# A change to a kernel

A Trainium2 kernel in raw Bass. Each change is traced through the code before it is run; then its result is given, and at the end why.

## The inputs

From the reference program:

~~~python
kernel_name = 'mk_metaformer_d2_conv_nhwc256_r4_c0e1d2'
~~~

The reference program's inputs, by name, type and shape:

~~~text
x: float32 [32, 16, 16, 64]
L0_conv_w1: float32 [3, 3, 64, 64]
L0_conv_b1: float32 [64]
L0_conv_w2: float32 [3, 3, 64, 64]
L0_conv_b2: float32 [64]
L0_ffn_router_w: float32 [8, 64]
L0_ffn_w1: float32 [8, 64, 64]
L0_ffn_b1: float32 [8, 64]
L0_ffn_w2: float32 [8, 64, 64]
L0_ffn_b2: float32 [8, 64]
L1_conv_Wd: float32 [8, 64, 64]
L1_conv_Wc: float32 [64, 512]
L1_conv_bc: float32 [64]
L1_ffn_Wr: float32 [64, 8]
L1_ffn_br: float32 [8]
L1_ffn_W1: float32 [8, 64, 64]
L1_ffn_b1: float32 [8, 64]
L1_ffn_g1: float32 [8, 64]
L1_ffn_be1: float32 [8, 64]
L1_ffn_m1: float32 [8, 64]
L1_ffn_v1: float32 [8, 64]
L1_ffn_W2: float32 [8, 64, 64]
L1_ffn_b2: float32 [8, 64]
L1_ffn_g2: float32 [8, 64]
L1_ffn_be2: float32 [8, 64]
L1_ffn_m2: float32 [8, 64]
L1_ffn_v2: float32 [8, 64]
L1_ffn_Wo: float32 [8, 64, 64]
L1_ffn_bo: float32 [8, 64]
~~~

## The kernel

This version passes the check below. Parts that the changes do not touch are left out, as marked.

~~~python
from contextlib import ExitStack
import concourse.bass as bass
from concourse import mybir
ALU = mybir.AluOpType
ACT = mybir.ActivationFunctionType
AX = mybir.AxisListType
F32 = mybir.dt.float32
F32R = mybir.dt.float32r
P = 128
B, H, W, C = 32, 16, 16, 64
E = 8
T = 4
NP = B // 2
KP = E // 2
# ... lines 15 to 17 left out
NG = 4
GP = NP // NG
# ... lines 20 to 23 left out
EPS_C, EPS_T, EPS_BN = 1e-6, 1e-5, 1e-3
ROUNDS = 3
DIRECTIONS = [(0, -1), (1, -1), (1, 0), (1, 1), (0, 1), (-1, 1), (-1, 0), (-1, -1)]
VECS = ["L0_ffn_b1", "L1_ffn_b1", "L1_ffn_g1", "L1_ffn_be1", "L1_ffn_m1", "L1_ffn_v1",
        "L1_ffn_b2", "L1_ffn_g2", "L1_ffn_be2", "L1_ffn_m2", "L1_ffn_v2"]
ROW = {name: KP * n for n, name in enumerate(VECS)}
ROW_GB1 = KP * len(VECS)
ROW_GB2 = ROW_GB1 + 1
ROW_BC = ROW_GB1 + 2
ROW_ROUTER = ROW_GB1 + 4
NROWS = ROW_ROUTER + E
def wait(eng, sem, value):
    if isinstance(value, int) and value <= 0:
        return
    eng.wait_ge(sem, value)
def rep(ap, axis, n):
    shape = list(ap.shape)
    shape[axis] = n
    return ap.broadcast_to(shape)
def metaformer_kernel(nc, a, out):
    ctx = ExitStack()
    with ctx:
        def sb(name, shape, dt=F32):
            return ctx.enter_context(nc.sbuf_tensor(name, shape, dt))
# ... lines 48 to 51 left out
        bank = [ctx.enter_context(nc.psum_tensor(f"bank{i}", [P, 512], F32)) for i in range(8)]
        x = sb("x", [P, NP, T * C])
        xn = sb("xn", [P, NP, T * C])
# ... lines 55 to 61 stand in the diff
        sel_f = sb("sel_f", [P, KP, P])
        sel = sb("sel", [P, KP, P], F32R)
        rank = sb("rank", [P, E])
        neg_half = sb("neg_half", [P, 16])
        pos_half = sb("pos_half", [P, 16])
# ... lines 67 to 75 stand in the diff
        b2rows = sb("b2rows", [P, C])
        router = sb("router", [P, 2, E], F32R)
        wd = sb("wd", [P, 4, C])
        wc = sb("wc", [C, 8, C])
        wdT = sb("wdT", [C, 8, 2, C])
        wcT = sb("wcT", [C, 8, C])
        vconv = sb("vconv", [P, 8, 2, C], F32R)
        f1f = sb("f1f", [P, E * C])
        f1s = sb("f1s", [P, 2, E * C], F32R)
        f2 = sb("f2", [P, KP, P])
# ... lines 86 to 89 left out
        bn1 = sb("bn1", [P, 2, KP])
        bn2 = sb("bn2", [P, 3, KP])
        bn_t = sb("bn_t", [P, 4, KP])
# ... lines 93 to 101 left out
        sumsq = sb("sumsq", [P, NP])
        xT = sb("xT", [P, 2, GP * P])
# ... lines 104 to 119 stand in the diff
        hl = sb("hl", [P, T2, 2, C], F32R)
# ... lines 121 to 130 left out
        cw = sb("cw", [P, T2, E])
# ... lines 132 to 148 stand in the diff
        S = sem
        x_in = [S(f"x_in{g}") for g in range(NG)]
# ... lines 151 to 164 stand in the diff
            S("m_" + n) for n in ("X", "xs", "L", "route", "C", "cs", "cb", "z", "act", "sc", "l2", "y", "yT", "yo", "res"))
        c_st, c_mv, c_ve, c_rs, c_xc, c_xn, c_hi, c_lo, c_X, c_xp, c_cv, c_cvs, c_bk, c_r1, c_r2 = (
            S("c_" + n) for n in ("st", "mv", "ve", "rs", "xc", "xn", "hi", "lo", "X", "xp", "cv", "cvs", "bk", "r1", "r2"))
# ... lines 168 to 172 left out
        x_dram = a["x"].rearrange("b h w c -> (b h w c)").rearrange("(i p n) -> p i n", p=P, n=T * C)
        o_dram = out.rearrange("b h w c -> (b h w c)").rearrange("(i p n) -> p i n", p=P, n=T * C)
        def blk(t, b):
# ... lines 176 to 191 stand in the diff
            for half in range(2):
                s = slice(C * half, C * (half + 1))
                sp.dma_start(vec_rows[ROW_GB1:ROW_GB1 + 1, s], a["L0_conv_b1"].rearrange("(a c) -> a c", a=1)).then_inc(w_vec, 16)
                sp.dma_start(vec_rows[ROW_GB2:ROW_GB2 + 1, s], a["L0_conv_b2"].rearrange("(a c) -> a c", a=1)).then_inc(w_vec, 16)
                sp.dma_start(vec_rows[ROW_ROUTER:NROWS, s], a["L0_ffn_router_w"]).then_inc(w_vec, 16)
# ... lines 197 to 210 left out
            sp.dma_start(wr[:, :], a["L1_ffn_Wr"]).then_inc(w_ffn, 16)
            sp.dma_start(br[:, :], rep(a["L1_ffn_br"].rearrange("(a e) -> a e", a=1), 0, P)).then_inc(w_ffn, 16)
            for b in range(NB):
                for q in range(2):
                    sp.wait_ge(f_res, 2 * b + q + 1)
# ... lines 216 to 222 stand in the diff
            g.memset(neg_half[:, :], -0.5).then_inc(consts, 1)
            g.memset(pos_half[:, :], 0.5).then_inc(consts, 1)
# ... lines 225 to 238 stand in the diff
            g.memset(same_img[:, :], 0.0).then_inc(consts, 1)
            for e in range(E):
                g.memset(rank[:, e:e + 1], float(E - e)).then_inc(consts, 1)
            pool.wait_ge(consts, 18)
            g.memset(same_img[0:C, 0:C], 1.0).then_inc(consts, 1)
            pool.wait_ge(consts, 19)
            g.memset(same_img[C:P, C:P], 1.0).then_inc(consts, 1)
            pool.wait_ge(consts, 20)
            def fill(tile, value, base, pattern):
# ... lines 248 to 256 stand in the diff
                    n += 1
            for base in (0, -E):
# ... lines 259 to 265 stand in the diff
                g.tensor_scalar(veps[:, :], mv2[:, gr % 2, :, 1], EPS_C, None, ALU.add).then_inc(a_veps, 1)
# ... lines 267 to 270 left out
            for gr in range(NG):
# ... lines 272 to 275 left out
                wait(pool, a_sqj, GP * (gr - 1))
                g.tensor_tensor(xcc[gr % 2][:, :, :], xn[:, GP * gr:GP * (gr + 1), :],
# ... lines 278 to 286 stand in the diff
                g.tensor_scalar(veps[:, 0:T2], mv[:, 0:T2, 1], eps, None, ALU.add).then_inc(s_ve, 1)
# ... lines 288 to 320 left out
            for g_ in range(2, NM + 1):
# ... lines 322 to 324 left out
                if g_ - 1 >= LAG:
                    wait(pool, d_acc, g_ - 1 - LAG)
                    g.tensor_tensor(fsum[:, :, :], fsum[:, :, :], xnc[:, (g_ - 1) % 2, T2:2 * T2], ALU.add).then_inc(d_acc, 1)
            pool.wait_ge(r_dve, R_CTAB)
            for b in range(NB):
                ct = rep(ctab[:, :].rearrange("p (o n) -> p o n", o=1), 1, 2)
                g.tensor_tensor(x[:, 2 * b:2 * b + 2, :], x[:, 2 * b:2 * b + 2, :], ct, ALU.add).then_inc(r_add, 1)
# ... lines 332 to 344 stand in the diff
                last.then_inc(s_st, 1)
                dve.wait_ge(s_st, b + 1)
                for t in range(n):
                    last = v.bn_aggr(mv[:, t, :], stats[:, t, :])
# ... lines 349 to 355 stand in the diff
                wait(dve, a_mv, gr)
# ... lines 357 to 370 left out
            def tok_mult(gr):
# ... lines 372 to 380 left out
                v.tensor_scalar(rmean[:, gr % 2, :], rsum[:, :], 1.0 / M, None, ALU.mult).then_inc(a_rmean, 1)
            def cov(gr):
                dve.wait_ge(a_trace, gr + 1)
                gs = slice(GP * gr, GP * (gr + 1))
                v.reciprocal(rtrace[:, gs], bank[6][:, gs]).then_inc(a_rtr, 1)
# ... lines 386 to 406 stand in the diff
            tok_mult(0)
# ... lines 408 to 412 left out
            tok_stats(3)
# ... lines 414 to 501 stand in the diff
                src = blk(x, b)
                token_stats(b, lambda t: src[:, t, :], T2, m_st, m_mv)
                dve.wait_ge(m_mv, b + 1)
                v.tensor_tensor(xc[:, :, :], src, over(mv[:, 0:T2, 0], T2), ALU.subtract).then_inc(m_xc, 1)
# ... lines 506 to 514 left out
            def route(b, part=None):
# ... lines 516 to 518 left out
                def step(ins):
# ... lines 520 to 613 left out
            def mix_stats(g_):
# ... lines 615 to 621 left out
                for b, s0 in mix_parts(g_):
                    src = blk(x, b)
# ... lines 624 to 704 left out
            for b in range(NB):
                for n in range(8):
# ... lines 707 to 711 left out
                    v.scalar_tensor_tensor(out=scaled[:, n % 2, :], in0=bank[2 + n % 2][:, :], scalar=bn2[:, 2, k:k + 1],
                                           in1=wspread[:, k, :], op0=ALU.max, op1=ALU.mult).then_inc(f_h2, 1)
# ... lines 714 to 716 left out
            ffn_add(NB - 1, 1)
# ... lines 718 to 723 stand in the diff
                    if gr or i:
                        act_e.wait_ge(a_sqj, GP * gr + i)
                    last = s.activation(sqj[:, :], xcc[gr % 2][:, i, :], ACT.Square, accum_out=sumsq[:, GP * gr + i:GP * gr + i + 1])
                    last.then_inc(a_sqj, 1)
                for c in range(2):
# ... lines 729 to 744 stand in the diff
            def evac_x(b, q):
                act_e.wait_ge(m_X, 2 * b + q + 1)
                s.activation(xs[:, b % 2, CH * q:CH * (q + 1)], bank[6 + q][:, :], ACT.Copy).then_inc(m_xs, 1)
            def hi(b, u, s_xn, s_hi, free):
                act_e.wait_ge(s_xn, b + 1)
# ... lines 750 to 804 left out
            def mix_pad(b, q):
# ... lines 806 to 808 left out
                src = bank[6 + q][:, :].rearrange("p (t i r w) -> p i r w t", t=T, i=2, r=H)
# ... lines 810 to 839 left out
            def evac_f(b, q):
                act_e.wait_ge(f_l3, KP * (2 * b + q + 1))
                wait(act_e, f_yo, 2 * b + q - 1)
                s.activation(yTs[:, q, :], bank[4 + q][:, 0:2 * P], ACT.Copy).then_inc(f_yT, 1)
            for b in range(NB):
                for n in range(8):
                    N, k = 8 * b + n, n % KP
# ... lines 847 to 853 stand in the diff
                        evac_f(b - 1, 1)
                    if n == 6:
                        evac_f(b, 0)
            evac_f(NB - 1, 1)
# ... lines 858 to 871 stand in the diff
                for c in range(2):
                    for i in range(GP):
# ... lines 874 to 880 left out
                wait(pe, a_A, gr - 1)
                for i in range(GP):
                    cs_ = slice(P * i, P * (i + 1))
                    for c in range(2):
# ... lines 885 to 968 stand in the diff
                    last = t.transpose(bank[6 + q][:, P * j:P * (j + 1)],
                                       hl[:, T * q + j, :, :].rearrange("p s c -> p (s c)").bitcast(F32), ident[:, :])
# ... lines 971 to 1007 left out
            def back(yt, s_yT, s_yo, b, q):
                pe.wait_ge(s_yT, 2 * b + q + 1)
                o = bank[4 + q][:, 2 * P:4 * P].rearrange("p (h j c) -> p j h c", h=2, j=2)
# ... lines 1011 to 1028 stand in the diff
                moe_c(b, 0)
                moe_c(b, 1)
# ... lines 1031 to 1063 left out
            def mix_conv(b, q):
# ... lines 1065 to 1067 left out
                for d, (dx, dy) in enumerate(DIRECTIONS):
                    src = xp[:, 2 * q:2 * q + 2, 1 - dy:1 - dy + H, 1 - dx:1 - dx + W]
# ... lines 1070 to 1111 left out
            last.then_inc(r_pe, 1)
            pe.wait_ge(r_dve, R_W)
# ... lines 1114 to 1120 stand in the diff
            last.then_inc(r_pe, 1)
            pe.wait_ge(r_dve, R_U8)
# ... lines 1123 to 1125 left out
            for k in range(KP):
                for j in range(T):
                    src = wrep[:, j, 2 * k:2 * k + 2, :].rearrange("p e c -> p (e c)")
# ... lines 1129 to 1140 left out
            def ffn2(N):
                b, n = divmod(N, 8)
                k = n % KP
                pe.wait_ge(f_h1, N + 1)
# ... lines 1145 to 1151 stand in the diff
                q, k = n // KP, n % KP
# ... lines 1153 to 1199 left out
~~~

## The check

Each version is built for the chip and then run in the instruction-level simulator with its race detector on. The run must end, and the outputs must be finite and agree with the reference within bounds. A version can fail by a data race, a semaphore race, a deadlock, NaN or inf, wrong values, a read of memory that it has not written, or a refusal by the build. The simulator fills memory that was never written with NaN and refuses most reads of bytes that still belong to an earlier tile. The race detector takes semaphore waits and drains, with what follows from them, as order. Queue order serves between TensorE's matmuls and transposes, except in the row-tile case below; on another engine it does not order a compute instruction's write after an earlier compute instruction's read, whatever the distance. It also counts as data races, when nothing orders them, two engines on one PSUM bank and 32-partition quadrant, reads included; two matmuls from different row tiles of one tiling mode into one bank and quadrant; and two Pool instructions in which different Q7 cores both read or both write the same 16 partitions, the cores being counted from each operand's start partition. A wait on an engine's compute instruction covers its earlier compute instructions. Most reads of SBUF or PSUM bytes last written under another tensor's name are refused, padding included.

## Change 1, to the kernel above

~~~diff
--- before.py
+++ after.py
@@ -55,7 +55,7 @@
         gate = sb("gate", [P, NP, C])
         xs_ffn = sb("xs_ffn", [P, NB, T2 * P], F32R)
         ident = sb("ident", [P, P])
-        ident15 = sb("ident15", [P, P])
+        two_ident15 = sb("two_ident15", [P, C])
         same_img = sb("same_img", [P, P])
         two_ident = sb("two_ident", [P, C])
         half_mean = sb("half_mean", [P, P])
@@ -67,9 +67,9 @@
         eps_vec = sb("eps_vec", [P, 2 * T2])
         vec_rows = sb("vec_rows", [NROWS, P])
         cols = sb("cols", [P, NROWS])
-        gw1 = sb("gw1", [P, P])
-        gw2 = sb("gw2", [P, P])
-        half_gb2 = sb("half_gb2", [P, 1])
+        gw1 = sb("gw1", [C, C])
+        gw2 = sb("gw2", [C, C])
+        half_gb2 = sb("half_gb2", [C, 1])
         w1f = sb("w1f", [P, E * C])
         w1s = sb("w1s", [P, 2, E * C], F32R)
         w2 = sb("w2", [P, KP, C])
@@ -104,16 +104,17 @@
         rtrace = sb("rtrace", [P, NP])
         trm = sb("trm", [P, NP])
         root = sb("root", [P, NP])
-        Am = sb("Am", [P, NP, P])
-        Ym = sb("Ym", [P, NP, P])
-        Zm = sb("Zm", [P, NP, P])
-        Tm = sb("Tm", [P, NP, P])
-        A15 = Tm
+        Ac = sb("Ac", [P, NP, C])
+        YZ = sb("YZ", [P, NP, 2, C])
+        Zd = sb("Zd", [P, NP, P])
+        Td = sb("Td", [P, NP, P])
         u_sum = sb("u_sum", [P, NP])
-        zu = sb("zu", [P, NP])
-        ycol = sb("ycol", [P, 3, NP])
-        g1 = sb("g1", [P, NP])
-        g2 = sb("g2", [P, 2, NP])
+        u_own = sb("u_own", [P, NP, 2])
+        z_own = sb("z_own", [P, NP, 2])
+        yv = sb("yv", [C, 4, NP, 2])
+        g1 = sb("g1", [C, NP * 2])
+        g2 = sb("g2", [C, NP, 2])
+        gsig = sb("gsig", [P, NP])
         gspread = sb("gspread", [P, NP, C])
         xc = sb("xc", [P, T2, C])
         xnb = sb("xnb", [P, 2, T2, C])
@@ -132,17 +133,17 @@
         chl = sb("chl", [P, T2, P // E, E], F32R)
         xp = sb("xp", [P, 4, PADH, PADW], F32R)
         cvs = sb("cvs", [P, 2, CH])
-        xcn = Zm[:, 0:NP // 2, :].rearrange("p i (u c) -> p (i u) c", c=C)
-        xnc = Ym[:, :, :].rearrange("p (v i) (t c) -> p v (i t) c", v=2, c=C)
+        xcn = Zd[:, 0:NP // 2, :].rearrange("p i (u c) -> p (i u) c", c=C)
+        xnc = YZ[:, :, :, :].rearrange("p (v i) t c -> p v (i t) c", v=2)
         hlc = xn[:, :, :].bitcast(F32R).rearrange("p (v i) (t s c) -> p v (i t) s c", v=2, t=2, s=2)
         fsum = sb("fsum", [P, T2, C])
-        feat = Tm[:, 8:10, :].rearrange("p i (u c) -> p (i u) c", u=2)
-        featT = Tm[0:C, 0:4, :].rearrange("p i n -> p (i n)")
+        feat = Td[:, 8:10, :].rearrange("p i (u c) -> p (i u) c", u=2)
+        featT = Td[0:C, 0:4, :].rearrange("p i n -> p (i n)")
         fl = sb("fl", [P, 4, T, E])
         fm = sb("fm", [P, 4, T])
-        wtT = Tm[0:E, 4:8, :].rearrange("p i n -> p (i n)")
-        wrep = Zm[:, :, :].rearrange("p (t e) (u c) -> p t (e u) c", t=T, u=2)
-        wspread = Am[:, :, :].rearrange("p (k i) n -> p k (i n)", k=KP)
+        wtT = Td[0:E, 4:8, :].rearrange("p i n -> p (i n)")
+        wrep = Zd[:, :, :].rearrange("p (t e) (u c) -> p t (e u) c", t=T, u=2)
+        wspread = YZ[:, :, :, :].rearrange("p (k i) t c -> p k (i t c)", k=KP)
         b2sel = sb("b2sel", [P, KP, E])
         u8 = sb("u8", [E, C])
         ctab = sb("ctab", [P, T * C])
@@ -151,14 +152,14 @@
         w_gate, w_moe, w_conv, w_ffn, w_vec = S("w_gate"), S("w_moe"), S("w_conv"), S("w_ffn"), S("w_vec")
         consts, consts_v, zeroed = S("consts"), S("consts_v"), S("zeroed")
         vecs_ready, cols_ready = S("vecs_ready"), S("cols_ready")
-        w_split = S("w_split")
+        w_hi, w_lo, f2_scaled, b2_sel, diag_zero = (S(n) for n in ("w_hi", "w_lo", "f2_scaled", "b2_sel", "diag_zero"))
         bn_step, bn_pow, s2_spread = S("bn_step"), S("bn_pow"), S("s2_spread")
         conv_wT, conv_wTs, conv_v, conv_vs = S("conv_wT"), S("conv_wTs"), S("conv_v"), S("conv_vs")
         a_stats, a_mv, a_veps, a_rstd, a_xc, a_xn = (S(n) for n in ("a_stats", "a_mv", "a_veps", "a_rstd", "a_xc", "a_xn"))
         a_rsum, a_rmean, a_xcc, a_sq, a_xT, a_xTs, a_gram = (S(n) for n in ("a_rsum", "a_rmean", "a_xcc", "a_sq", "a_xT", "a_xTs", "a_gram"))
-        a_trace, a_rtr, a_trm, a_root, a_A, a_A15, a_Z0, a_P0, a_Y0 = (S(n) for n in ("a_trace", "a_rtr", "a_trm", "a_root", "a_A", "a_A15", "a_Z0", "a_P0", "a_Y0"))
-        n_P, n_T, n_YZ, n_Y, n_Z = (S(n) for n in ("n_P", "n_T", "n_YZ", "n_Y", "n_Z"))
-        a_u, a_zu, a_zus, a_w, a_y = (S(n) for n in ("a_u", "a_zu", "a_zus", "a_w", "a_y"))
+        a_trace, a_rtr, a_trm, a_root, a_A, a_Z0, a_Zd, a_P0, a_Y0 = (S(n) for n in ("a_trace", "a_rtr", "a_trm", "a_root", "a_A", "a_Z0", "a_Zd", "a_P0", "a_Y0"))
+        n_P, n_T, n_YZ, n_C, n_Z = (S(n) for n in ("n_P", "n_T", "n_YZ", "n_C", "n_Z"))
+        a_us, a_u, a_zu, a_zus, a_w, a_yi, a_y = (S(n) for n in ("a_us", "a_u", "a_zu", "a_zus", "a_w", "a_yi", "a_y"))
         g_c1, g_r1, g_c2, g_s, g_sp, g_G, g_done = (S(n) for n in ("g_c1", "g_r1", "g_c2", "g_s", "g_sp", "g_G", "g_done"))
         m_gx, m_x1, m_st, m_mv, m_ve, m_rs, m_xc, m_xn, m_hi, m_lo, m_xr = (S("m_" + n) for n in ("gx", "x1", "st", "mv", "ve", "rs", "xc", "xn", "hi", "lo", "xr"))
         m_X, m_xs, m_L, m_route, m_C, m_cs, m_cb, m_z, m_act, m_sc, m_l2, m_y, m_yT, m_yo, m_res = (
@@ -176,16 +177,18 @@
             return t[:, bass.ds(2 * b, 2), :].rearrange("p i (t c) -> p (i t) c", c=C)
         def slots(g):
             return slice(0 if g < NB else T2, T2 if g < LAG else 2 * T2)
+        def halves(j):
+            return slice(C * j, C * (j + 1))
+        def on_diag(t, gr, j):
+            return t[halves(j), GP * gr:GP * (gr + 1), halves(j)]
         block = ctx.enter_context(nc.Block())
         @block.sync
         def _(sp):
             for g in range(NG):
                 sp.dma_start(x[:, GP * g:GP * (g + 1), :], x_dram[:, GP * g:GP * (g + 1), :]).then_inc(x_in[g], 16)
-            sp.wait_ge(zeroed, 7)
-            for half in range(2):
-                s = slice(C * half, C * (half + 1))
-                sp.dma_start(gw1[s, s], a["L0_conv_w1"][1, 1]).then_inc(w_gate, 16)
-                sp.dma_start(gw2[s, s], a["L0_conv_w2"][1, 1]).then_inc(w_gate, 16)
+            sp.dma_start(gw1[:, :], a["L0_conv_w1"][1, 1]).then_inc(w_gate, 16)
+            sp.dma_start(gw2[:, :], a["L0_conv_w2"][1, 1]).then_inc(w_gate, 16)
+            sp.wait_ge(zeroed, 3)
             for name in VECS:
                 sp.dma_start(vec_rows[ROW[name]:ROW[name] + KP, :],
                              a[name].rearrange("(k two) h -> k (two h)", two=2)).then_inc(w_vec, 16)
@@ -216,7 +219,7 @@
                     sp.dma_start(o_dram[:, 2 * b + q:2 * b + q + 1, :], x[:, 2 * b + q:2 * b + q + 1, :]).then_inc(stored, 16)
             sp.wait_ge(stored, 16 * NP)
         R_FEAT, R_FEATT, R_LOG, R_MAX, R_SUB, R_SUM, R_REC, R_W, R_WREP, R_WT, R_U8, R_CTAB, R_WS = range(1, 14)
-        W_GATE, W_VEC, W_MOE, W_CONV, W_FFN = 64, 16 * (len(VECS) + 7), 96, 48, 16 * 9
+        W_GATE, W_VEC, W_MOE, W_CONV, W_FFN = 32, 16 * (len(VECS) + 7), 96, 48, 16 * 9
         @block.gpsimd
         def _(pool):
             g = nc.gpsimd
@@ -225,14 +228,10 @@
             g.memset(eps_vec[:, 0:T2], EPS_C).then_inc(consts, 1)
             g.memset(eps_vec[:, T2:2 * T2], EPS_T).then_inc(consts, 1)
             g.memset(vec_rows[:, :], 0.0).then_inc(zeroed, 1)
-            g.memset(gw1[:, :], 0.0).then_inc(zeroed, 1)
-            g.memset(gw2[:, :], 0.0).then_inc(zeroed, 1)
             g.memset(b2rows[:, :], 0.0).then_inc(zeroed, 1)
             g.memset(f2[:, :, :], 0.0).then_inc(zeroed, 1)
-            g.memset(fsum[:, :, :], 0.0).then_inc(zeroed, 1)
-            g.memset(b2sel[:, :, :], 0.0).then_inc(zeroed, 1)
             g.memset(ident[:, :], 0.0).then_inc(consts, 1)
-            g.memset(ident15[:, :], 0.0).then_inc(consts, 1)
+            g.memset(two_ident15[:, :], 0.0).then_inc(consts, 1)
             g.memset(two_ident[:, :], 0.0).then_inc(consts, 1)
             g.memset(half_mean[:, :], 0.0).then_inc(consts, 1)
             g.memset(sel_f[:, :, :], 0.0).then_inc(consts, 1)
@@ -248,9 +247,8 @@
                 return g.affine_select(out=tile, in_=tile, compare_op=ALU.not_equal, fill=value, base=base,
                                        pattern=pattern, channel_multiplier=1)
             fill(ident[:, :], 1.0, 0, [[-1, P]]).then_inc(consts, 1)
-            fill(ident15[:, :], 1.5, 0, [[-1, P]]).then_inc(consts, 1)
-            n = 22
-            for tile, value, step in ((two_ident, 1.0, (0, -C)), (half_mean, 1.0 / B, (0, -C, C))):
+            n = 21
+            for tile, value, step in ((two_ident, 1.0, (0, -C)), (two_ident15, 1.5, (0, -C)), (half_mean, 1.0 / B, (0, -C, C))):
                 for base in step:
                     pool.wait_ge(consts, n)
                     fill(tile[:, :], value, base, [[-1, tile.shape[1]]]).then_inc(consts, 1)
@@ -259,7 +257,7 @@
                 pool.wait_ge(consts, n)
                 fill(sel_f[:, :, :].rearrange("p k (u h) -> p k u h", u=2), 1.0, base, [[-2, KP], [-1, 2], [0, C]]).then_inc(consts, 1)
                 n += 1
-            pool.wait_ge(zeroed, 7)
+            pool.wait_ge(zeroed, 3)
             def tok_rstd(gr):
                 pool.wait_ge(a_mv, gr + 1)
                 wait(pool, a_rstd, gr)
@@ -278,9 +276,33 @@
                                 rep(rmean[:, gr % 2, :].rearrange("p (n o) -> p n o", o=1), 2, M), ALU.subtract).then_inc(a_xcc, 1)
             pool.wait_ge(a_trm, 1)
             g.tensor_tensor(root[:, :], trm[:, :], pos_half[:, :], ALU.pow).then_inc(a_root, 1)
+            g.memset(xp[:, :, :, :].bitcast(F32), 0.0).then_inc(consts_v, 1)
+            g.memset(chl[:, :, :, :].bitcast(F32), 0.0).then_inc(consts_v, 1)
+            g.memset(fsum[:, :, :], 0.0).then_inc(consts_v, 1)
+            pool.wait_ge(consts_v, 3)
+            pool.wait_ge(cols_ready, 1)
+            col = lambda name: cols[:, ROW[name]:ROW[name] + KP]
+            for i, n in enumerate("12"):
+                g.tensor_scalar(bn_t[:, 2 * i, :], col("L1_ffn_v" + n), EPS_BN, None, ALU.add).then_inc(bn_step, 1)
             for i in range(2):
                 pool.wait_ge(bn_step, i + 1)
                 g.tensor_tensor(bn_t[:, 2 * i + 1, :], bn_t[:, 2 * i, :], neg_half[:, 0:KP], ALU.pow).then_inc(bn_pow, 1)
+            for i, (n, bn) in enumerate((("1", bn1), ("2", bn2))):
+                pool.wait_ge(bn_pow, i + 1)
+                k = 2 + 4 * i
+                g.tensor_tensor(bn[:, 0, :], bn_t[:, 2 * i + 1, :], col("L1_ffn_g" + n), ALU.mult).then_inc(bn_step, 1)
+                g.tensor_tensor(bn_t[:, 2 * i, :], col("L1_ffn_b" + n), col("L1_ffn_m" + n), ALU.subtract).then_inc(bn_step, 1)
+                pool.wait_ge(bn_step, k + 2)
+                g.tensor_tensor(bn_t[:, 2 * i + 1, :], bn_t[:, 2 * i, :], bn[:, 0, :], ALU.mult).then_inc(bn_step, 1)
+                pool.wait_ge(bn_step, k + 3)
+                g.tensor_tensor(bn[:, 1, :], bn_t[:, 2 * i + 1, :], col("L1_ffn_be" + n), ALU.add).then_inc(bn_step, 1)
+            pool.wait_ge(bn_step, 10)
+            g.tensor_scalar(bn2[:, 2, :], bn2[:, 1, :], -1.0, None, ALU.mult).then_inc(bn_step, 1)
+            for i, (lo, src, high) in enumerate(((router[:, 1, :], cols[:, ROW_ROUTER:NROWS], router[:, 0, :]),
+                                                 (w1s[:, 1, :], w1f[:, :], w1s[:, 0, :]),
+                                                 (f1s[:, 1, :], f1f[:, :], f1s[:, 0, :]))):
+                pool.wait_ge(w_hi, i + 1)
+                g.tensor_tensor(lo, src, high.bitcast(F32), ALU.subtract).then_inc(w_lo, 1)
             pool.wait_ge(g_done, 2)
             def norm_rstd(b, eps, s_mv, s_ve, s_rs, s_used):
                 pool.wait_ge(s_mv, b + 1)
@@ -332,13 +354,6 @@
         @block.vector
         def _(dve):
             v = nc.vector
-            def split(hi, lo, src):
-                v.tensor_copy(hi, src).then_inc(w_split, 1)
-                split.n += 1
-                dve.wait_ge(w_split, split.n)
-                v.tensor_tensor(lo, src, hi.bitcast(F32), ALU.subtract).then_inc(w_split, 1)
-                split.n += 1
-            split.n = 0
             def token_stats(b, src, n, s_st, s_mv, free=None):
                 for t in range(n):
                     last = v.bn_stats(stats[:, t, :], src(t))
@@ -349,7 +364,10 @@
                 last.then_inc(s_mv, 1)
             def over(col, n, c=C):
                 return rep(col.rearrange("p (n o) -> p n o", o=1), 2, c)
-            flat = lambda t, gr: t[:, GP * gr:GP * (gr + 1), :].rearrange("p i n -> p (i n)")
+            v.memset(Zd[:, :, :], 0.0).then_inc(diag_zero, 1)
+            v.memset(Td[:, :, :], 0.0).then_inc(diag_zero, 1)
+            v.memset(z_own[:, :, :], 0.0).then_inc(diag_zero, 1)
+            v.memset(b2sel[:, :, :], 0.0).then_inc(diag_zero, 1)
             def tok_stats(gr):
                 dve.wait_ge(x_in[gr], 16)
                 xg = x[:, GP * gr:GP * (gr + 1), :].rearrange("p i (t c) -> p (i t) c", c=C)
@@ -386,21 +404,13 @@
                 v.tensor_scalar(trm[:, gs], bank[6][:, gs], 1.0 / M, None, ALU.mult).then_inc(a_trm if gr == NG - 1 else a_rtr, 1)
                 dve.wait_ge(a_rtr, 2 * gr + 1)
                 dve.wait_ge(a_gram, gr + 1)
-                for i in range(GP):
-                    last = v.scalar_tensor_tensor(out=Am[:, GP * gr + i, :], in0=bank[gr % 2][:, P * i:P * (i + 1)],
-                                                  scalar=rtrace[:, GP * gr + i:GP * gr + i + 1], in1=same_img[:, :],
-                                                  op0=ALU.mult, op1=ALU.mult)
+                for j in range(2):
+                    gram = bank[gr % 2][halves(j), :].rearrange("p (i n) -> p i n", n=P)[:, :, halves(j)]
+                    last = v.tensor_tensor(Ac[halves(j), gs, :], gram, over(rtrace[halves(j), gs], GP), ALU.mult)
                 last.then_inc(a_A, 1)
                 dve.wait_ge(a_A, gr + 1)
-                i15 = rep(ident15[:, :].rearrange("p (o n) -> p o n", o=1), 1, GP)
-                v.tensor_scalar(A15[:, gs, :], Am[:, gs, :], 1.5, None, ALU.mult).then_inc(a_A15, 1)
-                v.scalar_tensor_tensor(out=Zm[:, gs, :], in0=Am[:, gs, :], scalar=-0.5, in1=i15,
+                v.scalar_tensor_tensor(out=YZ[:, gs, 1, :], in0=Ac[:, gs, :], scalar=-0.5, in1=rep(two_ident15[:, :].rearrange("p (o n) -> p o n", o=1), 1, GP),
                                        op0=ALU.mult, op1=ALU.add).then_inc(a_Z0, 1)
-            def first_y(gr):
-                dve.wait_ge(a_P0, gr + 1)
-                dve.wait_ge(a_A15, gr + 1)
-                v.scalar_tensor_tensor(out=flat(Ym, gr), in0=bank[2 + gr % 2][:, :], scalar=-0.5, in1=flat(A15, gr),
-                                       op0=ALU.mult, op1=ALU.add).then_inc(a_Y0, 1)
             tok_stats(0)
             tok_sub(0)
             tok_stats(1)
@@ -414,88 +424,76 @@
             tok_mult(2)
             tok_sub(3)
             cov(1)
-            first_y(0)
+            dve.wait_ge(vecs_ready, 1)
+            v.tensor_copy(cols[:, :], bank[7][:, 0:NROWS]).then_inc(cols_ready, 1)
             tok_mult(3)
+            dve.wait_ge(cols_ready, 1)
+            v.tensor_scalar(half_gb2[:, :], cols[0:C, ROW_GB2:ROW_GB2 + 1], 0.5, None, ALU.mult).then_inc(cols_ready, 1)
             cov(2)
-            first_y(1)
             cov(3)
-            first_y(2)
-            first_y(3)
-            for r in range(ROUNDS):
-                for gr in range(NG):
-                    n = NG * r + gr
-                    dve.wait_ge(n_P, n + 1)
-                    i15 = rep(ident15[:, :].rearrange("p (o n) -> p o n", o=1), 1, GP)
-                    v.scalar_tensor_tensor(out=Tm[:, GP * gr:GP * (gr + 1), :],
-                                           in0=bank[gr % 2][:, :].rearrange("p (i n) -> p i n", n=P), scalar=-0.5, in1=i15,
-                                           op0=ALU.mult, op1=ALU.add).then_inc(n_T, 1)
-                    if gr >= 1:
-                        dve.wait_ge(n_YZ, n)
-                        v.tensor_copy(flat(Zm, gr - 1), bank[4 + (gr - 1) % 2][:, :]).then_inc(n_Z, 1)
-                dve.wait_ge(n_YZ, NG * (r + 1))
-                v.tensor_copy(flat(Zm, NG - 1), bank[4 + (NG - 1) % 2][:, :]).then_inc(n_Z, 1)
-            dve.wait_ge(vecs_ready, 1)
-            v.tensor_copy(cols[:, :], bank[0][:, 0:NROWS]).then_inc(cols_ready, 1)
-            dve.wait_ge(cols_ready, 1)
-            v.tensor_scalar(half_gb2[:, :], cols[:, ROW_GB2:ROW_GB2 + 1], 0.5, None, ALU.mult).then_inc(cols_ready, 1)
-            dve.wait_ge(n_Y, NG * ROUNDS)
-            v.tensor_reduce(u_sum[:, :], Ym[:, :, :], AX.X, ALU.add).then_inc(a_u, 1)
+            def diagonals(n):
+                gr = n % NG
+                dve.wait_ge(n_C, n + 1)
+                for j in range(2):
+                    last = v.tensor_copy(on_diag(Zd, gr, j), YZ[halves(j), GP * gr:GP * (gr + 1), 1, :])
+                last.then_inc(n_Z, 1)
+            def row_sums(gr):
+                gs = slice(GP * gr, GP * (gr + 1))
+                dve.wait_ge(n_C, NG * (ROUNDS - 1) + gr + 1)
+                v.tensor_reduce(u_sum[:, gs], YZ[:, gs, 0, :], AX.X, ALU.add).then_inc(a_us, 1)
+                dve.wait_ge(a_us, gr + 1)
+                own = rep(same_img[:, 0:P:C].rearrange("p (o n) -> p o n", o=1), 1, GP)
+                v.tensor_tensor(u_own[:, gs, :], over(u_sum[:, gs], GP, 2), own, ALU.mult).then_inc(a_u, 1)
+            dve.wait_ge(diag_zero, 4)
+            for n in range(NG * ROUNDS):
+                gr = n % NG
+                dve.wait_ge(n_P, n + 1)
+                for j in range(2):
+                    p = bank[gr % 2][halves(j), 0:GP * C].rearrange("p (i c) -> p i c", c=C)
+                    i15 = rep(two_ident15[halves(j), :].rearrange("p (o n) -> p o n", o=1), 1, GP)
+                    last = v.scalar_tensor_tensor(out=on_diag(Td, gr, j), in0=p, scalar=-0.5, in1=i15, op0=ALU.mult, op1=ALU.add)
+                last.then_inc(n_T, 1)
+                if 1 <= n <= NG * (ROUNDS - 1):
+                    diagonals(n - 1)
+                if n > NG * (ROUNDS - 1):
+                    row_sums(gr - 1)
+                if n == 7:
+                    dve.wait_ge(bn_step, 11)
+                    for half in range(2):
+                        first = b2sel[halves(half), :, :].rearrange("p k e -> p (k e)")
+                        v.tensor_copy(first[:, half:half + 3 * (E + 2) + 1:E + 2], bn2[halves(half), 1, :]).then_inc(b2_sel, 1)
+                if n == 8:
+                    dve.wait_ge(s2_spread, 1)
+                    dve.wait_ge(w_ffn, W_FFN)
+                    v.tensor_tensor(f2[:, :, :], f2[:, :, :], bank[6][:, :].rearrange("p (k n) -> p k n", n=P), ALU.mult).then_inc(f2_scaled, 1)
+                if n == 10:
+                    dve.wait_ge(conv_vs, 1)
+                    v8 = bank[7][:, :].rearrange("p (d o) -> p d o", d=8)
+                    v.tensor_tensor(vconv[:, :, 1, :], v8, vconv[:, :, 0, :].bitcast(F32), ALU.subtract).then_inc(conv_vs, 1)
+            row_sums(NG - 1)
+            for j in range(2):
+                v.tensor_scalar(yv[:, 1, :, j], u_sum[halves(j), :], 1.5 / C, None, ALU.mult).then_inc(a_yi, 1)
+            dve.wait_ge(a_root, 1)
+            for j in range(2):
+                v.tensor_copy(yv[:, 0, :, j], root[halves(j), :]).then_inc(a_yi, 1)
             dve.wait_ge(a_zu, 1)
-            v.tensor_copy(zu[:, :], bank[7][:, 0:NP]).then_inc(a_zus, 1)
-            dve.wait_ge(a_u, 1)
-            v.tensor_scalar(ycol[:, 0, :], u_sum[:, :], 1.5 / C, None, ALU.mult).then_inc(a_y, 1)
+            for j in range(2):
+                v.tensor_copy(z_own[halves(j), :, j], bank[4][0:C, j:2 * NP:2]).then_inc(a_zus, 1)
             dve.wait_ge(a_w, 1)
+            dve.wait_ge(a_yi, 4)
+            yf = yv[:, :, :, :].rearrange("p k i j -> p k (i j)")
+            v.scalar_tensor_tensor(out=yf[:, 2, :], in0=bank[5][0:C, 0:2 * NP], scalar=-0.5 / C, in1=yf[:, 1, :],
+                                   op0=ALU.mult, op1=ALU.add).then_inc(a_y, 1)
             dve.wait_ge(a_y, 1)
-            v.scalar_tensor_tensor(out=ycol[:, 1, :], in0=bank[6][:, 32:32 + NP], scalar=-0.5 / C, in1=ycol[:, 0, :],
-                                   op0=ALU.mult, op1=ALU.add).then_inc(a_y, 1)
-            dve.wait_ge(a_y, 2)
-            dve.wait_ge(a_root, 1)
-            v.tensor_tensor(ycol[:, 2, :], ycol[:, 1, :], root[:, :], ALU.mult).then_inc(a_y, 1)
+            v.tensor_tensor(yf[:, 3, :], yf[:, 2, :], yf[:, 0, :], ALU.mult).then_inc(a_y, 1)
             dve.wait_ge(g_s, 1)
-            v.tensor_scalar(g2[:, 1, :], g2[:, 0, :], 0.5, 0.5, ALU.mult, ALU.add).then_inc(g_sp, 1)
-            dve.wait_ge(g_sp, 1)
-            v.tensor_tensor(gspread[:, :, :], over(g2[:, 1, :], NP), rep(two_ident[:, :].rearrange("p (o c) -> p o c", o=1), 1, NP),
-                            ALU.mult).then_inc(g_sp, 1)
-            split(router[:, 0, :], router[:, 1, :], cols[:, ROW_ROUTER:NROWS])
-            dve.wait_ge(w_moe, W_MOE)
-            split(w1s[:, 0, :], w1s[:, 1, :], w1f[:, :])
-            dve.wait_ge(w_ffn, W_FFN)
-            split(f1s[:, 0, :], f1s[:, 1, :], f1f[:, :])
-            v.tensor_copy(sel[:, :, :], sel_f[:, :, :]).then_inc(w_split, 1)
-            assert split.n == 6
-            col = lambda name: cols[:, ROW[name]:ROW[name] + KP]
-            for i, n in enumerate("12"):
-                v.tensor_scalar(bn_t[:, 2 * i, :], col("L1_ffn_v" + n), EPS_BN, None, ALU.add).then_inc(bn_step, 1)
-            for i, (n, bn) in enumerate((("1", bn1), ("2", bn2))):
-                dve.wait_ge(bn_pow, i + 1)
-                k = 2 + 4 * i
-                v.tensor_tensor(bn[:, 0, :], bn_t[:, 2 * i + 1, :], col("L1_ffn_g" + n), ALU.mult).then_inc(bn_step, 1)
-                v.tensor_tensor(bn_t[:, 2 * i, :], col("L1_ffn_b" + n), col("L1_ffn_m" + n), ALU.subtract).then_inc(bn_step, 1)
-                dve.wait_ge(bn_step, k + 2)
-                v.tensor_tensor(bn_t[:, 2 * i + 1, :], bn_t[:, 2 * i, :], bn[:, 0, :], ALU.mult).then_inc(bn_step, 1)
-                dve.wait_ge(bn_step, k + 3)
-                v.tensor_tensor(bn[:, 1, :], bn_t[:, 2 * i + 1, :], col("L1_ffn_be" + n), ALU.add).then_inc(bn_step, 1)
-            dve.wait_ge(bn_step, 10)
-            v.tensor_scalar(bn2[:, 2, :], bn2[:, 1, :], -1.0, None, ALU.mult).then_inc(bn_step, 1)
-            for k in range(KP):
-                for half in range(2):
-                    s = slice(C * half, C * (half + 1))
-                    v.tensor_copy(b2sel[s, k, 2 * k + half:2 * k + half + 1], bn2[s, 1, k:k + 1]).then_inc(bn_step, 1)
-            dve.wait_ge(s2_spread, 1)
-            v.tensor_tensor(f2[:, :, :], f2[:, :, :], bank[5][:, :].rearrange("p (k n) -> p k n", n=P), ALU.mult).then_inc(bn_step, 1)
-            dve.wait_ge(conv_wT, 1)
-            for half in range(2):
-                last = v.tensor_copy(wdT[:, :, half, :], bank[2][0:C, :].rearrange("p (d c) -> p d c", d=8))
-            last.then_inc(conv_wTs, 1)
-            v.tensor_copy(wcT[:, :, :].rearrange("p d c -> p (d c)"), bank[3][0:C, :]).then_inc(conv_wTs, 1)
-            dve.wait_ge(conv_v, 1)
-            v8 = bank[4][:, :].rearrange("p (d o) -> p d o", d=8)
-            v.tensor_copy(vconv[:, :, 0, :], v8).then_inc(conv_vs, 1)
-            dve.wait_ge(conv_vs, 1)
-            v.tensor_tensor(vconv[:, :, 1, :], v8, vconv[:, :, 0, :].bitcast(F32), ALU.subtract).then_inc(conv_vs, 1)
-            v.memset(xp[:, :, :, :].bitcast(F32), 0.0).then_inc(consts_v, 1)
-            v.memset(chl[:, :, :, :].bitcast(F32), 0.0).then_inc(consts_v, 1)
-            dve.wait_ge(consts_v, 2)
+            for j in range(2):
+                v.tensor_scalar(gsig[halves(j), :], g2[:, :, j], 0.5, 0.5, ALU.mult, ALU.add).then_inc(g_sp, 1)
+            dve.wait_ge(g_sp, 2)
+            for i in range(2):
+                h8 = slice(8 * i, 8 * (i + 1))
+                v.tensor_tensor(gspread[:, h8, :], over(gsig[:, h8], 8), rep(two_ident[:, :].rearrange("p (o c) -> p o c", o=1), 1, 8),
+                                ALU.mult).then_inc(g_sp, 1)
             def moe_norm(b):
                 dve.wait_ge(m_x1, b + 1)
                 wait(dve, m_ve, b)
@@ -718,6 +716,16 @@
         @block.scalar
         def _(act_e):
             s = nc.scalar
+            def z_diagonals(gr):
+                act_e.wait_ge(a_Z0, gr + 1)
+                act_e.wait_ge(diag_zero, 1)
+                for j in range(2):
+                    last = s.activation(on_diag(Zd, gr, j), YZ[halves(j), GP * gr:GP * (gr + 1), 1, :], ACT.Copy)
+                last.then_inc(a_Zd, 1)
+            def first_y(gr):
+                act_e.wait_ge(a_P0, gr + 1)
+                s.activation(YZ[:, GP * gr:GP * (gr + 1), 0, :], bank[2 + gr % 2][:, 0:GP * C].rearrange("p (i c) -> p i c", c=C),
+                             ACT.Copy).then_inc(a_Y0, 1)
             for gr in range(NG):
                 act_e.wait_ge(a_xcc, gr + 1)
                 for i in range(GP):
@@ -729,16 +737,41 @@
                     act_e.wait_ge(a_xT, 2 * gr + c + 1)
                     wait(act_e, a_gram, gr)
                     s.activation(xT[:, c, :], bank[4 + c][:, :], ACT.Copy).then_inc(a_xTs, 1)
-            for r in range(ROUNDS):
-                for gr in range(NG):
-                    act_e.wait_ge(n_YZ, NG * r + gr + 1)
-                    s.activation(Ym[:, GP * gr:GP * (gr + 1), :].rearrange("p i n -> p (i n)"), bank[2 + gr % 2][:, :],
-                                 ACT.Copy).then_inc(n_Y, 1)
+                if gr:
+                    z_diagonals(gr - 1)
+                    first_y(gr - 1)
+            z_diagonals(NG - 1)
+            first_y(NG - 1)
+            for n in range(NG * ROUNDS):
+                gr = n % NG
+                act_e.wait_ge(n_YZ, n + 1)
+                s.activation(YZ[:, GP * gr:GP * (gr + 1), :, :].rearrange("p i s c -> p (i s c)"), bank[2 + gr % 2][:, :],
+                             ACT.Copy).then_inc(n_C, 1)
+                if n == 0:
+                    act_e.wait_ge(cols_ready, 1)
+                    act_e.wait_ge(w_moe, W_MOE)
+                    act_e.wait_ge(w_ffn, W_FFN)
+                    s.activation(router[:, 0, :], cols[:, ROW_ROUTER:NROWS], ACT.Copy).then_inc(w_hi, 1)
+                if n == 1:
+                    s.activation(w1s[:, 0, :], w1f[:, :], ACT.Copy).then_inc(w_hi, 1)
+                if n == 2:
+                    s.activation(f1s[:, 0, :], f1f[:, :], ACT.Copy).then_inc(w_hi, 1)
+                if n == 3:
+                    act_e.wait_ge(consts, 30)
+                    s.activation(sel[:, :, :], sel_f[:, :, :], ACT.Copy).then_inc(w_hi, 1)
+                if n in (4, 5):
+                    act_e.wait_ge(conv_wT, 1)
+                    s.activation(wdT[:, :, n - 4, :], bank[4][0:C, :].rearrange("p (d c) -> p d c", d=8), ACT.Copy).then_inc(conv_wTs, 1)
+                if n == 6:
+                    s.activation(wcT[:, :, :].rearrange("p d c -> p (d c)"), bank[5][0:C, :], ACT.Copy).then_inc(conv_wTs, 1)
+                if n == 9:
+                    act_e.wait_ge(conv_v, 1)
+                    s.activation(vconv[:, :, 0, :], bank[7][:, :].rearrange("p (d o) -> p d o", d=8), ACT.Copy).then_inc(conv_vs, 1)
             act_e.wait_ge(g_c1, 1)
             act_e.wait_ge(cols_ready, 2)
-            s.activation(g1[:, :], bank[7][:, 32:32 + NP], ACT.Relu, bias=cols[:, ROW_GB1:ROW_GB1 + 1]).then_inc(g_r1, 1)
+            s.activation(g1[:, :], bank[6][0:C, 0:2 * NP], ACT.Relu, bias=cols[0:C, ROW_GB1:ROW_GB1 + 1]).then_inc(g_r1, 1)
             act_e.wait_ge(g_c2, 1)
-            s.activation(g2[:, 0, :], bank[6][:, 64:64 + NP], ACT.Tanh, scale=0.5, bias=half_gb2[:, 0:1]).then_inc(g_s, 1)
+            s.activation(g2[:, :, :].rearrange("p i j -> p (i j)"), bank[7][0:C, 0:2 * NP], ACT.Tanh, scale=0.5, bias=half_gb2[:, 0:1]).then_inc(g_s, 1)
             for i in range(2):
                 act_e.wait_ge(g_G, i + 1)
                 s.activation(gate[:, 8 * i:8 * (i + 1), :].rearrange("p i c -> p (i c)"), bank[i][:, :], ACT.Copy).then_inc(g_done, 1)
@@ -847,7 +880,7 @@
                     act_e.wait_ge(f_z1, N + 1)
                     wait(act_e, f_z2, N - 1)
                     if N == 0:
-                        act_e.wait_ge(bn_step, 19)
+                        act_e.wait_ge(bn_step, 11)
                     s.activation(act[:, n % 2, :], bank[6 + n % 2][:, :], ACT.Relu, scale=bn1[:, 0, k:k + 1],
                                  bias=bn1[:, 1, k:k + 1]).then_inc(f_h1, 1)
                     if n == 2 and b:
@@ -858,14 +891,14 @@
         @block.tensor
         def _(pe):
             t = nc.tensor
-            def square_a(gr):
-                pe.wait_ge(a_A, gr + 1)
+            def first_product(gr):
+                pe.wait_ge(a_Zd, gr + 1)
                 wait(pe, a_Y0, gr - 1)
                 for i in range(GP):
                     k = GP * gr + i
-                    last = t.matmul(bank[2 + gr % 2][:, P * i:P * (i + 1)], Am[:, k, :], Am[:, k, :], start=True, stop=True)
+                    last = t.matmul(bank[2 + gr % 2][:, C * i:C * (i + 1)], Zd[:, k, :], Ac[:, k, :], start=True, stop=True)
                 last.then_inc(a_P0, 1)
-            pe.wait_ge(consts, 29)
+            pe.wait_ge(consts, 30)
             for gr in range(NG):
                 pe.wait_ge(a_xcc, gr + 1)
                 wait(pe, a_xTs, 2 * gr)
@@ -885,84 +918,82 @@
                         last = t.matmul(bank[gr % 2][:, cs_], xT[:, c, cs_], xT[:, c, cs_], start=(c == 0), stop=(c == 1))
                 last.then_inc(a_gram, 1)
                 if gr:
-                    square_a(gr - 1)
-            square_a(NG - 1)
-            def prod_p(r, gr):
-                n = NG * r + gr
-                pe.wait_ge(a_Y0, gr + 1)
-                if r == 0:
-                    pe.wait_ge(a_Z0, gr + 1)
+                    first_product(gr - 1)
+                if gr == 1:
+                    pe.wait_ge(w_vec, W_VEC)
+                    t.transpose(bank[7][:, 0:NROWS], vec_rows[:, :], ident[0:NROWS, 0:NROWS]).then_inc(vecs_ready, 1)
+            first_product(NG - 1)
+            def prod_p(n):
+                gr = n % NG
+                if n < NG:
+                    pe.wait_ge(a_Y0, gr + 1)
                     pe.wait_ge(a_A, NG)
-                wait(pe, n_Y, n - NG + 1)
+                wait(pe, n_C, n - NG + 1)
                 wait(pe, n_Z, n - NG + 1)
                 wait(pe, n_T, n - 1)
                 for i in range(GP):
                     k = GP * gr + i
-                    last = t.matmul(bank[gr % 2][:, P * i:P * (i + 1)], Zm[:, k, :], Ym[:, k, :], start=True, stop=True)
+                    last = t.matmul(bank[gr % 2][:, C * i:C * (i + 1)], Zd[:, k, :], YZ[:, k, 0, :], start=True, stop=True)
                 last.then_inc(n_P, 1)
-            def prod_yz(r, gr):
-                n = NG * r + gr
+            def prod_yz(n):
+                gr = n % NG
                 pe.wait_ge(n_T, n + 1)
-                wait(pe, n_Y, n - 1)
-                wait(pe, n_Z, n - 1)
-                if r == 0:
+                wait(pe, n_C, n - 1)
+                if n == 0:
                     pe.wait_ge(a_Y0, NG)
-                for b0, src in ((2, Ym), (4, Zm)):
-                    for i in range(GP):
-                        k = GP * gr + i
-                        last = t.matmul(bank[b0 + gr % 2][:, P * i:P * (i + 1)], Tm[:, k, :], src[:, k, :], start=True, stop=True)
+                for i in range(GP):
+                    k = GP * gr + i
+                    last = t.matmul(bank[2 + gr % 2][:, P * i:P * (i + 1)], Td[:, k, :],
+                                    YZ[:, k, :, :].rearrange("p s c -> p (s c)"), start=True, stop=True)
                 last.then_inc(n_YZ, 1)
-            for r in range(ROUNDS):
-                prod_p(r, 0)
-                prod_p(r, 1)
-                prod_yz(r, 0)
-                prod_p(r, 2)
-                prod_yz(r, 1)
-                prod_p(r, 3)
-                prod_yz(r, 2)
-                prod_yz(r, 3)
-            pe.wait_ge(w_vec, W_VEC)
-            pe.wait_ge(n_T, NG * ROUNDS)
-            t.transpose(bank[0][:, 0:NROWS], vec_rows[:, :], ident[0:NROWS, 0:NROWS]).then_inc(vecs_ready, 1)
-            pe.wait_ge(a_u, 1)
-            pe.wait_ge(n_Z, NG * ROUNDS)
+            prod_p(0)
+            prod_p(1)
+            for n in range(NG * ROUNDS):
+                prod_yz(n)
+                if n + 2 < NG * ROUNDS:
+                    prod_p(n + 2)
+                if n == 2:
+                    pe.wait_ge(w_conv, W_CONV)
+                    pe.wait_ge(a_xTs, 2 * NG)
+                    for k in range(4):
+                        t.transpose(bank[4][0:C, P * k:P * (k + 1)], wd[:, k, :], ident[:, :])
+                    for d in range(8):
+                        last = t.transpose(bank[5][0:C, C * d:C * (d + 1)], wc[:, d, :], ident[0:C, 0:C])
+                    last.then_inc(conv_wT, 1)
+                if n == 6:
+                    pe.wait_ge(bn_step, 10)
+                    pe.wait_ge(a_trm, 1)
+                    for k in range(KP):
+                        last = t.transpose(bank[6][:, P * k:P * (k + 1)], rep(bn2[:, 0, k:k + 1], 1, P), ident[:, :])
+                    last.then_inc(s2_spread, 1)
+                if n == 7:
+                    pe.wait_ge(conv_wTs, 3)
+                    pe.wait_ge(cols_ready, 1)
+                    for d in range(8):
+                        last = t.matmul(bank[7][:, C * d:C * (d + 1)],
+                                        wdT[:, d, :, :].rearrange("p o c -> p (o c)"),
+                                        wcT[:, d, :], start=True, stop=True)
+                    last.then_inc(conv_v, 1)
             for i in range(NP):
-                last = t.matmul(bank[7][:, i:i + 1], Zm[:, i, :], u_sum[:, i:i + 1], start=True, stop=True)
+                if i % GP == 0:
+                    pe.wait_ge(a_u, i // GP + 1)
+                last = t.matmul(bank[4][0:C, 2 * i:2 * i + 2], YZ[:, i, 1, :], u_own[:, i, :], start=True, stop=True)
             last.then_inc(a_zu, 1)
-            pe.wait_ge(a_zus, 1)
-            pe.wait_ge(a_trm, 1)
-            pe.wait_ge(a_rtr, 7)
+            pe.wait_ge(a_zus, 2)
             for i in range(NP):
-                last = t.matmul(bank[6][:, 32 + i:33 + i], Ym[:, i, :], zu[:, i:i + 1], start=True, stop=True)
+                last = t.matmul(bank[5][0:C, 2 * i:2 * i + 2], YZ[:, i, 0, :], z_own[:, i, :], start=True, stop=True)
             last.then_inc(a_w, 1)
-            pe.wait_ge(a_y, 3)
+            pe.wait_ge(a_y, 2)
             pe.wait_ge(w_gate, W_GATE)
-            t.matmul(bank[7][:, 32:32 + NP], gw1[:, :], ycol[:, 2, :], start=True, stop=True).then_inc(g_c1, 1)
+            pe.wait_ge(f2_scaled, 1)
+            t.matmul(bank[6][0:C, 0:2 * NP], gw1[:, :], yv[:, 3, :, :].rearrange("p i j -> p (i j)"), start=True, stop=True).then_inc(g_c1, 1)
             pe.wait_ge(g_r1, 1)
-            t.matmul(bank[6][:, 64:64 + NP], gw2[:, :], g1[:, :], start=True, stop=True).then_inc(g_c2, 1)
-            pe.wait_ge(g_sp, 2)
-            pe.wait_ge(cols_ready, 1)
+            pe.wait_ge(conv_vs, 2)
+            t.matmul(bank[7][0:C, 0:2 * NP], gw2[:, :], g1[:, :], start=True, stop=True).then_inc(g_c2, 1)
             for i in range(2):
+                pe.wait_ge(g_sp, 3 + i)
                 t.matmul(bank[i][:, :], same_img[:, :], gspread[:, 8 * i:8 * (i + 1), :].rearrange("p i c -> p (i c)"),
                          start=True, stop=True).then_inc(g_G, 1)
-            pe.wait_ge(bn_step, 10)
-            pe.wait_ge(n_Z, NG * ROUNDS)
-            for k in range(KP):
-                last = t.transpose(bank[5][:, P * k:P * (k + 1)], rep(bn2[:, 0, k:k + 1], 1, P), ident[:, :])
-            last.then_inc(s2_spread, 1)
-            pe.wait_ge(w_conv, W_CONV)
-            pe.wait_ge(n_Y, NG * ROUNDS)
-            for k in range(4):
-                t.transpose(bank[2][0:C, P * k:P * (k + 1)], wd[:, k, :], ident[:, :])
-            for d in range(8):
-                last = t.transpose(bank[3][0:C, C * d:C * (d + 1)], wc[:, d, :], ident[0:C, 0:C])
-            last.then_inc(conv_wT, 1)
-            pe.wait_ge(conv_wTs, 2)
-            for d in range(8):
-                last = t.matmul(bank[4][:, C * d:C * (d + 1)],
-                                wdT[:, d, :, :].rearrange("p o c -> p (o c)"),
-                                wcT[:, d, :], start=True, stop=True)
-            last.then_inc(conv_v, 1)
             def moe_x(b, q):
                 pe.wait_ge(m_lo, b + 1)
                 for j in range(T):
@@ -1011,18 +1042,13 @@
                 for j in range(2):
                     last = t.transpose(o[:, j], yt[:, q, P * j:P * (j + 1)], ident[:, :])
                 last.then_inc(s_yo, 1)
-            pe.wait_ge(g_c2, 1)
-            pe.wait_ge(g_s, 1)
-            pe.wait_ge(a_zus, 1)
             moe_x(0, 0)
             moe_x(0, 1)
-            pe.wait_ge(w_split, 7)
+            pe.wait_ge(w_lo, 3)
             moe_logits(0, 0)
             moe_logits(0, 1)
             pe.wait_ge(g_done, 2)
-            pe.wait_ge(conv_wTs, 2)
-            pe.wait_ge(conv_vs, 2)
-            pe.wait_ge(bn_step, 20)
+            pe.wait_ge(w_hi, 4)
             for b in range(NB):
                 more = b + 1 < NB
                 pe.wait_ge(m_chl, 2 * b + 2)
@@ -1114,7 +1140,7 @@
             for j in range(T):
                 last = t.transpose(bank[3][0:E, P * j:P * (j + 1)], fl[:, 3, j, :], ident[:, :])
             last.then_inc(r_pe, 1)
-            pe.wait_ge(bn_step, 19)
+            pe.wait_ge(b2_sel, 2)
             pe.wait_ge(c_r2, 2 * NB)
             for k in range(KP):
                 last = t.matmul(bank[4][0:E, 0:C], b2sel[:, k, :], fo[:, k, :], start=(k == 0), stop=(k == KP - 1))
@@ -1145,7 +1171,7 @@
                 wait(pe, f_h2, N - 1)
                 if N < 2:
                     pe.wait_ge(r_dve, R_WS + 3)
-                    pe.wait_ge(bn_step, 20)
+                    pe.wait_ge(f2_scaled, 1)
                 t.matmul(bank[2 + n % 2][:, :], f2[:, k, :], act[:, n % 2, :], start=True, stop=True).then_inc(f_z2, 1)
             def ffn3(N):
                 b, n = divmod(N, 8)
~~~

### Trace

1. Hunks in order.
- Tensors: `ident15` becomes `two_ident15` [P,C]; `gw1`, `gw2`, `half_gb2` shrink to C partitions.
- Am/Ym/Zm/Tm become `Ac`, `YZ`, `Zd`, `Td`; `u_own`, `z_own`, `yv`, `gsig` are new.
- Views: `xcn` and `wrep` on `Zd`, `xnc` and `wspread` both on `YZ`, `feat`/`featT`/`wtT` on `Td`.
- Semaphores: `w_split` becomes `w_hi`/`w_lo`; `f2_scaled`, `b2_sel`, `diag_zero`, `a_Zd`, `n_C`, `a_us`, `a_yi` are new.
- SP: two gate DMAs, `zeroed` 3, `W_GATE` 32.
- Pool: fills, xp/chl/fsum memsets, the bn chain and low parts move here.
- DVE: compact covariance, Newton loop, cols copy, gate tail.
- ACT: Zd diagonals, Y0, YZ copy, weight copies, conv copies.
- PE: compact products; setup work goes to banks 4 to 7 inside the loop; waits renamed.

2. Counts. `consts`: 4 + 5 + 1 + 8 = 18, `same_img` makes 20, ident 21, then `n = 21`; two_ident 2, two_ident15 2, half_mean 3 give 28, sel_f gives 30. PE waits 30. `zeroed`: vec_rows, b2rows, f2 = 3. Gate DMAs: 2 × 16 = 32, and they fill `gw1` and `gw2` entirely, so no memset is owed. Four 8 KiB tensors become 28 KiB in all, so space shrinks.

3. Covariance. `gram` is [64,4,64] from the diagonal blocks, times `rtrace` broadcast. DVE waits `a_rtr` 2gr+1 (1,3,5,7) and `a_gram`. Is `two_ident15` ready for `a_Z0`? DVE has no printed consts wait there, but `a_gram` comes from PE after `pe.wait_ge(consts, 30)`, so it is. `Ac` stacks both blocks; `Zd^T @ Ac` is Z0·A = 1.5A − 0.5A², the old Y0.

4. Could the prologue deadlock? ACT trip 1 does squares, xTs, then `z_diagonals(0)` (needs cov(0)) and `first_y(0)` (needs `a_P0` 1). PE trip 1 does gram(1), then `first_product(0)` on `a_Zd` 1, then the vec transpose. DVE does cov(1), which needs only gram(1), then `vecs_ready`, then `tok_mult(3)`. Nothing in PE trip 1 needs xcc(3). Trip 3: Pool's xcc(3) needs `a_sqj` 8, given by ACT's trip-1 squares before its diagonals. cov(0) lies in left-out lines; the old `first_y(0)` after cov(1) places it earlier. The prologue moves forward.

5. Zero backgrounds. `z_diagonals` waits `diag_zero` 1, which is the Zd memset, first in DVE order. DVE waits `diag_zero` 4 before writing Td, Zd, b2sel or z_own.

6. Newton loop, n=0: p0, p1 wait `a_Y0` and `a_A` 4; T0; yz0 waits `n_T` 1 and `a_Y0` 4, so bank 2 is free. ACT copies n=0. n=5: `prod_p(5)` waits `n_C` 2, `n_Z` 2, `n_T` 4, i.e. copy 1, diagonals 1, T3: group 1's previous values and bank 1 free. `prod_yz(5)` waits `n_C` 4, so bank 3's copy 3 is done. n=11: `prod_p(11)` needs `n_Z` 8; DVE runs `diagonals(0..7)`, exactly 8. Order p(n), yz(n−1) on PE matches DVE's T(n) then diagonals(n−1), so no cycle.

7. Write-after-read in the loop. ACT copy n over YZ group gr against DVE's `diagonals(n-4)`: copy waits `n_YZ`, PE waited `n_T` n+1, whose DVE instruction follows those reads. DVE's Td write n against PE's yz(n−4): `n_P` n+1 comes from a matmul issued after yz(n−2). DVE's Zd write against PE's p(n) and ACT's first diagonals: `n_C` n+1 follows `n_YZ`, PE order behind it. YZ columns i,s,c match the bank layout P·i + 64·s + c.

8. Banks 4 to 7 in the loop. The Trainium skill's page "PSUM — Partial Sum Buffer" makes any two engines in one bank and quadrant a collision, reads too.
- Banks 4, 5 at n=2: `a_xTs` 8 ends ACT's reads. ACT empties them at 4, 5, 6; PE waits `conv_wTs` 3 at n=7 before later use.
- Bank 6 at n=6: `a_trm` 1 is DVE's last trace read. DVE reads at n=8; PE waits `f2_scaled` before gw1's matmul.
- Bank 7: cols transpose at gr 1, `cols_ready` 1 before conv at n=7; ACT reads at 9, DVE at 10 after `conv_vs` 1, PE waits `conv_vs` 2 before gw2's matmul. ACT and DVE never overlap.

9. Waits for setup. ACT n=0 needs `cols_ready` and DMAs. Pool reaches the bn chain after `a_trm`; steps: 2, 4, 5, 6, 8, 9, 10, 11. `bn_t[:, 2i]` is overwritten only after `bn_pow`, and `bn_t[:, 2i+1]` after step k+2, which covers the multiply that read it. PE n=6 needs step 10, which depends on no later PE work. Pool's `w_hi` 3 comes from ACT n=2. DVE n=10 needs ACT n=9, needing T9 only. No cycle. All these Pool operands start at partition 0, so the Trainium skill's GPSIMD warning about cores crossing partitions is not met.

10. `b2sel` slice: half, half+10, half+20, half+30 equals 8k + 2k + half; the end is 31 or 32, inside 32. Its memset is covered by step 5, and PE waits `b2_sel` 2.

11. Gate tail. `same_img[:, 0:P:C]` picks columns 0 and 64, so `u_own` masks by half. Row sums wait `n_C` 9..12. `YZ[:,i,1,:]` as lhsT gives [64,2] in bank 4; `z_own` gets each half on its own partitions, the rest zero. `yv[:,1]` and `yv[:,0]` are four writes, `a_yi` 4. Result 1.5/C·u − 0.5/C·Y Z u, times root, as before. Shapes [64,32] run through gw1, Relu, gw2, Tanh. `gsig` halves, `g_sp` 2, then gspread at 3 and 4; PE waits 3+i. DVE ops with two SBUF inputs all start them in one quadrant; shifts 0↔64 are single-SBUF-input or PSUM reads.

12. Removed waits. `moe_x(0,·)` writes banks 6 and 7 without `g_s`: PE waited `g_sp` 4, behind DVE's `g_s` wait; bank 6's Relu read is behind `g_r1`. Weights: `w_lo` 3 implies `w_hi` 3, `w_moe`, `w_ffn`. `sel` is behind `w_hi` 4. DVE without its own w_moe wait gets it through ACT's `conv_vs`. DVE's dropped `consts_v` wait: `bn_step` 11 comes after Pool's three memsets and its own wait on them.

13. `wspread` and `xnc` now share YZ. Can wspread overwrite live xnc? The last printed xnc reader is Pool's fsum accumulation, and wspread is R_WS, last of the route chain starting at R_FEAT, built from fsum. The exact `d_acc` wait is left out, but feat cannot be right without it; `wrep` over `xcn` sits on the same chain. First xnc writes come after the gate, past PE's `a_w`. Same tensor name, so no alias refusal.

14. Forecast: no fault found. The riskiest new access is `wspread` over `xnc` in YZ, closed as far as printed by the R_FEAT to R_WS chain after `g.tensor_tensor(fsum...)`; next are the shared banks 6 and 7, closed by `pe.wait_ge(f2_scaled, 1)` and `pe.wait_ge(conv_vs, 2)`. The version is expected to pass.

Verdict before the run: it passes the check (chance of passing: 86 in 100).

### Result

The version passed the check.

## Why change 1 passed

A near version failed with a data race:

~~~text
PsumBankConflict: PSUM bank conflict (core 0): Activation READ(bank2) and the earlier DVE READ(bank2) both use PSUM bank 2, partitions 0-31, and nothing orders them: the earlier instruction is DVE instruction #175 and engine Activation is only synchronized with DVE instructions through #172.
Prior Instruction I-710 : DVE TensorCopy wait:S[n_YZ]>=1 out=[dt.float32@Zd_set:[[2048, 64], [128, 4], [1, 64]]] in=[dt.float32@bank2_set+64:[[512, 64], [128, 4], [1, 64]]] 
Current Instruction I-2471 : ACT Activation wait:S[n_YZ]>=1 out=[dt.float32@YZ_set:[[2048, 128], [1, 512]]] in=[dt.float32@bank2_set:[[512, 128], [1, 512]], 0, 1, 0] func=ActivationFunctionType.Copy  update:S[n_C]++1
~~~

From that version to this one:

~~~diff
--- before.py
+++ after.py
@@ -434,8 +434,7 @@
             def diagonals(n):
                 gr = n % NG
-                dve.wait_ge(n_YZ, n + 1)
+                dve.wait_ge(n_C, n + 1)
                 for j in range(2):
-                    z = bank[2 + gr % 2][halves(j), :].rearrange("p (i s c) -> p i s c", s=2, c=C)[:, :, 1, :]
-                    last = v.tensor_copy(on_diag(Zd, gr, j), z)
+                    last = v.tensor_copy(on_diag(Zd, gr, j), YZ[halves(j), GP * gr:GP * (gr + 1), 1, :])
                 last.then_inc(n_Z, 1)
             def row_sums(gr):
@@ -941,5 +940,4 @@
                 pe.wait_ge(n_T, n + 1)
                 wait(pe, n_C, n - 1)
-                wait(pe, n_Z, min(n - 1, NG * (ROUNDS - 1)))
                 if n == 0:
                     pe.wait_ge(a_Y0, NG)
~~~

The easiest place to break is the split of one product between two engines. `prod_yz(n)` puts Y and Z in one bank, `bank[2 + gr % 2]`. ACT copies the whole bank to `YZ` and increments `n_C`; DVE must then place Z's blocks in `Zd`.

In the near version DVE waited on `n_YZ` and read the bank's Z columns itself. The message names that pair: I-710, a DVE read of bank 2, and I-2471, ACT's copy, both after `n_YZ` >= 1, with nothing between them. Reading different columns does not help: the check's rule, also on the Trainium skill's PSUM page, is bank and 32-partition quadrant, two reads included.

This version has `dve.wait_ge(n_C, n + 1)` and takes Z from `YZ[halves(j), GP * gr:GP * (gr + 1), 1, :]`. In the loop ACT is then the only reader of that Y/Z product in banks 2 and 3, and DVE reads SBUF after the copy has completed. The wait also orders DVE's read after ACT's write of `YZ`.

Dropping PE's `n_Z` wait from `prod_yz` is sound for the same reason: `wait(pe, n_C, n - 1)` covers the bank's only reader, copy n-2. `prod_p` still waits on `n_Z` before it reads `Zd`. On the chip: not run.

The trace in hindsight. Steps 6 and 7 decided the loop: they traced `n_C`, `n_Z` and the order of copy and diagonals. They never said that ACT and DVE could meet in banks 2 and 3, and step 8 checked only banks 4 to 7, so the main risk closed only by implication.

Step 4, "needs only gram(1)": `cov(1)` also waits `a_trace` 2 and, on its own engine, `a_rtr` 3.

Step 9, "needing T9 only": ACT n=9 also waits `conv_v` 1, from PE n=7, which waits `conv_wTs` 3. Still no cycle.

Steps 4 and 13 rested partly on left-out lines: the place of `cov(0)`, and the accesses to `xnc` and `wspread`. The pass settles both for the simulator.

To carry over. When one matmul result that fills a PSUM bank feeds two engines, check that their reads of that bank are ordered wherever they share a 32-partition quadrant, even if the columns differ; if one engine copies it to SBUF and the other reads that copy, the other must wait for the copy, not only for the matmul.
